# A change to a kernel

A Trainium2 kernel in Tile for eight cores. Each change is traced through the code before it is run; then its result is given, and at the end why.

## The inputs

From the reference program:

~~~python
kernel_name = 'mk_recurrent_d1_jaxref_r4_5c5fb3'
~~~

The reference program's inputs, by name, type and shape, before any split over the cores:

~~~text
L0_attn_x: bfloat16 [32, 512, 256]
L0_attn_x_proj_w: bfloat16 [64, 256]
L0_attn_dt_proj_w: bfloat16 [256, 32]
L0_attn_dt_proj_b: bfloat16 [256]
L0_attn_A_log: bfloat16 [256, 16]
L0_attn_D: bfloat16 [256]
L0_attn_x_proj_b_w: bfloat16 [64, 256]
L0_attn_dt_proj_b_w: bfloat16 [256, 32]
L0_attn_dt_proj_b_b: bfloat16 [256]
L0_attn_A_b_log: bfloat16 [256, 16]
L0_attn_D_b: bfloat16 [256]
L0_ffn_Wp1: bfloat16 [256, 128]
L0_ffn_bp1: bfloat16 [128]
L0_ffn_Wp2: bfloat16 [128, 8]
L0_ffn_bp2: bfloat16 [8]
L0_ffn_W1: bfloat16 [8, 256, 512]
L0_ffn_b1: bfloat16 [8, 512]
L0_ffn_W2: bfloat16 [8, 512, 256]
L0_ffn_b2: bfloat16 [8, 256]
L0_ffn_Wo: bfloat16 [256, 256]
L0_ffn_bo: bfloat16 [256]
~~~

## The kernel

This version passes the check below.

~~~python
import concourse.bass as bass
import concourse.tile as tile
from concourse import mybir
from concourse.kernels.custom_comms.mesh import tile_mesh_allgather_device
F32 = mybir.dt.float32
BF = mybir.dt.bfloat16
ACTF = mybir.ActivationFunctionType
ALU = mybir.AluOpType
ET = mybir.EngineType
NB, L, DI, NS, R = 4, 512, 256, 16, 32
P = "L0_attn_"
Q = "L0_ffn_"
LA = 11
SK = 4
def input_shard_spec():
    return {"L0_attn_x": (("core_a", "core_b", "hbm"), None, None)}
def is_b(b, k, s):
    if b == 0 and k == 0 and s < 2:
        return False
    if b == NB - 1 and k == 1 and s >= NS - SK:
        return False
    return s % 4 != 0
def kernel(tc, ins, outs):
    nc = tc.nc
    x_in, out = ins[P + "x"], outs[0]
    V, S, G, T, SY = nc.vector, nc.scalar, nc.gpsimd, nc.tensor, nc.sync
    from contextlib import ExitStack
    with ExitStack() as st:
        cst = st.enter_context(tc.sbuf_pool(name="cst", bufs=1))
        wk = st.enter_context(tc.sbuf_pool(name="wk", bufs=2))
        hp = st.enter_context(tc.sbuf_pool(name="hp", bufs=5))
        dgp = st.enter_context(tc.sbuf_pool(name="dgp", bufs=4))
        drp = st.enter_context(tc.tile_pool(name="drp", bufs=1, space=bass.MemoryType.DRAM))
        bxp = st.enter_context(tc.psum_pool(name="bxp", bufs=2))
        yp = st.enter_context(tc.psum_pool(name="yp", bufs=1))
        mp = st.enter_context(tc.psum_pool(name="mp", bufs=2))
        st.enter_context(tc.manual_schedule(engines={ET.PE, ET.Activation, ET.DVE, ET.Pool}))
        def ps(shape, dt=F32):
            return mp.tile(shape, dt, name="m", tag="m")
        xs = [cst.tile([128, 4, DI], BF, name="x%d" % b) for b in range(NB)]
        def ldx(b):
            SY.dma_start(out=xs[b][:], in_=x_in[b, :, :].rearrange("(j p) d -> p j d", p=128))
        xl = cst.tile([4, DI], BF, name="xl")
        pw = cst.tile([64, 2, DI], BF, name="pw")
        dtw = cst.tile([128, 2, 2, R], BF, name="dtw")
        al = cst.tile([128, 2, 2, NS], BF, name="al")
        dsm = cst.tile([128, 2, 2, 2], BF, name="dsm")
        wp1 = cst.tile([128, 2, 128], BF, name="wp1")
        wp2 = cst.tile([128, 8], BF, name="wp2")
        bp1 = cst.tile([128, 1], BF, name="bp1")
        bp2 = cst.tile([1, 8], BF, name="bp2")
        wo = cst.tile([128, 2, DI], BF, name="wo")
        bo = cst.tile([1, DI], BF, name="bo")
        names = (("dt_proj_w", "A_log", "D", "dt_proj_b"), ("dt_proj_b_w", "A_b_log", "D_b", "dt_proj_b_b"))
        for q in range(2):
            SY.dma_start(out=xs[0][:, 2 * q:2 * q + 2, :], in_=x_in[0, q * 256:q * 256 + 256, :].rearrange("(j p) d -> p j d", p=128))
        for k, (a, b_, c, d_) in enumerate(names):
            S.dma_start(out=al[:, :, k, :], in_=ins[P + b_][:, :].rearrange("(h p) r -> p h r", p=128))
        G.dma_start(out=pw[:, 0, :], in_=ins[P + "x_proj_w"][:, :])
        S.dma_start(out=dtw[:, :, 0, :], in_=ins[P + names[0][0]][:, :].rearrange("(h p) r -> p h r", p=128))
        G.dma_start(out=pw[:, 1, :], in_=ins[P + "x_proj_b_w"][:, :])
        S.dma_start(out=dtw[:, :, 1, :], in_=ins[P + names[1][0]][:, :].rearrange("(h p) r -> p h r", p=128))
        for k, (a, b_, c, d_) in enumerate(names):
            SY.dma_start(out=dsm[:, 1, k, :], in_=ins[P + d_][:].rearrange("(h p) -> p h", p=128))
        SY.dma_start(out=xl[:], in_=x_in[:, L - 1, :])
        SY.dma_start(out=wp1[:], in_=ins[Q + "Wp1"][:, :].rearrange("(h p) d -> p h d", p=128))
        SY.dma_start(out=bp1[:], in_=ins[Q + "bp1"][:].unsqueeze(1))
        SY.dma_start(out=wp2[:], in_=ins[Q + "Wp2"][:, :])
        SY.dma_start(out=bp2[:], in_=ins[Q + "bp2"][:].unsqueeze(0))
        for k, (a, b_, c, d_) in enumerate(names):
            SY.dma_start(out=dsm[:, 0, k, :], in_=ins[P + c][:].rearrange("(h p) -> p h", p=128))
        for b in range(1, NB):
            ldx(b)
        SY.dma_start(out=wo[:], in_=ins[Q + "Wo"][:, :].rearrange("(h p) d -> p h d", p=128))
        SY.dma_start(out=bo[:], in_=ins[Q + "bo"][:].unsqueeze(0))
        zt = wk.tile([128, 4, 512], BF, name="h1", bufs=1)
        G.memset(zt[:], 0.0)
        img = [drp.tile([16, 65536], BF, name="img%d" % k) for k in range(2)]
        for k in (1, 0):
            for q in range(4):
                SY.dma_start(out=img[k][q * 4:q * 4 + 4, :].rearrange("c (p f) -> p c f", p=128), in_=zt[:])
        ones = cst.tile([128, 128], BF, name="ones")
        ident = cst.tile([128, 128], BF, name="ident")
        identf = cst.tile([4, 4], F32, name="identf")
        mhalf = cst.tile([128, 4], F32, name="mhalf")
        mvx = cst.tile([128, NB + 1, 4, 2], F32, name="mvx")
        rsx = cst.tile([128, NB + 1, 4], F32, name="rsx")
        pre = cst.tile([128, 1], F32, name="pre")
        V.memset(ones[:], 1.0)
        V.memset(mhalf[:], -0.5)
        V.memset(mvx[:], 1.0)
        S.activation(pre[:], mhalf[:, 0:1], ACTF.Exp)
        eps = cst.tile([128, 1], F32, name="eps")
        V.memset(eps[:], 1e-5)
        G.affine_select(out=ident[:], in_=ones[:], pattern=[[1, 128]], compare_op=ALU.is_equal, fill=0.0, base=0, channel_multiplier=-1)
        G.tensor_copy(identf[:], ident[:4, :4])
        at = [cst.tile([128, 1025], BF, name="a%d" % i) for i in range(LA)]
        for t in at:
            G.memset(t[:, 0:1025:512], 0.0)
        def stats(b, js):
            bs = [wk.tile([128, 6], F32, name="bs", bufs=6) for _ in js]
            for q, j in zip(bs, js):
                V.bn_stats(q[:], xs[b][:, j, :])
            for q, j in zip(bs, js):
                V.bn_aggr(mvx[:, b, j, :], q[:])
        def rstd(b, n=4):
            v = wk.tile([128, 4], F32, name="ve")
            V.tensor_scalar(v[:, 0:n], mvx[:, b, 0:n, 1], 1e-5, None, ALU.add)
            G.tensor_tensor(rsx[:, b, 0:n], v[:, 0:n], mhalf[:, 0:n], ALU.pow)
        xn = {}
        def norm(b, j):
            if j == 0:
                xn[b] = wk.tile([128, 4, DI], BF, name="xn", tag="t2", bufs=3)
            V.tensor_scalar(xn[b][:, j, :], xs[b][:, j, :], mvx[:, b, j, 0:1], rsx[:, b, j:j + 1], ALU.subtract, ALU.mult)
        xnT = [cst.tile([128, 2, 512], BF, name="xnT%d" % b) for b in range(NB)]
        def tpose_pe(b):
            m = ps([128, 2, 4, 128], BF)
            for j in range(4):
                for h in range(2):
                    T.transpose(m[:, h, j, :], xn[b][:, j, h * 128:h * 128 + 128], ident[:])
            return m[:].rearrange("p h j t -> p h (j t)")
        Wd = [[cst.tile([128, 2, DI], BF, name="Wd%d%d" % (k, q)) for q in range(2)] for k in range(2)]
        pbT = cst.tile([128, 2, 64], BF, name="pbT")
        BC = [cst.tile([128, 4, 64], BF, name="BC%d" % b) for b in range(NB)]
        de = [[cst.tile([128, 2, 512], F32, name="de%d%d" % (b, k)) for k in range(2)] for b in range(NB)]
        uT = [[cst.tile([128, 4, DI], BF, name="uT%d%d" % (b, k)) for k in range(2)] for b in range(NB)]
        CTd = [drp.tile([32, 512], BF, name="CTd%d" % b) for b in range(NB)]
        dsf = cst.tile([128, 2, 2, 2], F32, name="dsf")
        gt = [cst.tile([128, 4, DI], BF, name="gt%d" % b) for b in range(NB)]
        def bc_pe(b):
            m = ps([128, 4, 64])
            for j in range(4):
                for h in range(2):
                    T.matmul(m[:, j, :], xnT[b][:, h, j * 128:j * 128 + 128], pbT[:, h, :], start=(h == 0), stop=(h == 1))
            return m
        def sp_pe(b, k, h):
            m = ps([128, 512])
            sp_mm(m[:], b, k, h)
            return m
        def sp_mm(o, b, k, h):
            for q in range(2):
                for hi in range(2):
                    T.matmul(o, Wd[k][q][:, hi, h * 128:h * 128 + 128], xnT[b][:, hi, :], start=(q == 0 and hi == 0), stop=(q == 1 and hi == 1))
        def sp_act(m, b, k, h):
            S.activation(de[b][k][:, h, :], m[:], ACTF.Softplus, bias=dsf[:, 1, k, h:h + 1])
        def utr_pe(u):
            m = ps([128, 2, 4, 128], BF)
            for h in range(2):
                for j in range(4):
                    T.transpose(m[:, h, j, :], u[:, h, j * 128:j * 128 + 128], ident[:])
            return m
        def ut_out(b, k):
            return uT[b][k][:].rearrange("p j (h d) -> p h j d", h=2)
        def ct_pe(b):
            m = ps([32, 512])
            for h in range(2):
                T.matmul(m[:], pbT[:, h, 32:64], xnT[b][:, h, :], start=(h == 0), stop=(h == 1))
            return m
        def ct_act(m, b, eng=None):
            ct = wk.tile([32, 512], BF, name="ct")
            if eng is None:
                S.activation(ct[:], m[:], ACTF.Copy)
            else:
                eng.tensor_copy(ct[:], m[:])
            SY.dma_start(out=CTd[b][:], in_=ct[:])
        def warm(n):
            m = ps([128, 4, 128])
            for j in range(n):
                T.matmul(m[:], ones[:], ones[:].unsqueeze(1).to_broadcast([128, 4, 128]), start=(j == 0), stop=(j == n - 1))
        def preload(fn):
            S.activation(pre[:], eps[:, 0:1], fn)
        LR = NB
        aneg = cst.tile([128, 2, 2, NS], F32, name="aneg")
        S.activation(aneg[:], al[:], ACTF.Exp)
        V.tensor_scalar(aneg[:], aneg[:], -1.0, None, ALU.mult)
        preload(ACTF.Sqrt)
        stats(0, (0, 1))
        stats(0, (2, 3))
        warm(9)
        mp_ = ps([128, 2, 2, 32], BF)
        for h in range(2):
            for k in range(2):
                T.transpose(mp_[:, h, k, :], pw[32:64, k, h * 128:h * 128 + 128], ident[32:64, 32:64], tile_position=(32, 0))
        m = ps([32, 2, 2, 128], BF)
        for k in range(2):
            for h in range(2):
                T.transpose(m[:, k, h, :], dtw[:, h, k, :], ident[:])
        dtwT = cst.tile([32, 2, DI], BF, name="dtwT")
        S.activation(dtwT[:].rearrange("p k (h d) -> p k h d", h=2), m[:], ACTF.Copy)
        sd = wk.tile([128, 4], F32, name="ve")
        S.activation(sd[:], mvx[:, 0, :, 1], ACTF.Sqrt, bias=eps[:, 0:1])
        V.reciprocal(rsx[:, 0, :], sd[:])
        for j in range(4):
            norm(0, j)
        mw = bxp.tile([128, 2, 512], F32, name="bx")
        for k in range(2):
            for hi in range(2):
                T.matmul(mw[:, k, hi * DI:hi * DI + DI], pw[0:32, k, hi * 128:hi * 128 + 128], dtwT[:, k, :], start=(hi == 0), stop=(hi == 1))
        S.activation(Wd[0][0][:].rearrange("p a d -> p (a d)"), mw[:, 0, :], ACTF.Copy)
        preload(ACTF.Softplus)
        wp1f = cst.tile([128, 2, 128], F32, name="wp1f")
        bp1f = cst.tile([128, 1], F32, name="bp1f")
        G.tensor_copy(dsf[:, 1], dsm[:, 1])
        G.tensor_copy(wp1f[:], wp1[:])
        G.tensor_copy(bp1f[:], bp1[:])
        V.tensor_tensor(Wd[0][1][:].rearrange("p a d -> p (a d)"), mw[:, 0, :], Wd[0][0][:].rearrange("p a d -> p (a d)"), ALU.subtract)
        warm(5)
        mt = tpose_pe(0)
        S.activation(xnT[0][:, 0, :], mt[:, 0, :], ACTF.Copy)
        V.tensor_copy(xnT[0][:, 1, :], mt[:, 1, :])
        for h in range(2):
            S.activation(pbT[:].rearrange("p h (q k s) -> p h k q s", q=2, k=2)[:, h], mp_[:, h].rearrange("p k (q s) -> p k q s", q=2), ACTF.Copy)
        S.activation(Wd[1][0][:].rearrange("p a d -> p (a d)"), mw[:, 1, :], ACTF.Copy)
        bsl = wk.tile([128, 6], F32, name="bs", bufs=6)
        V.bn_stats(bsl[:4], xl[:])
        V.bn_aggr(mvx[:4, LR, 0, :], bsl[:4])
        rstd(LR, 1)
        V.tensor_tensor(Wd[1][1][:].rearrange("p a d -> p (a d)"), mw[:, 1, :], Wd[1][0][:].rearrange("p a d -> p (a d)"), ALU.subtract)
        xln = cst.tile([4, DI], F32, name="xln")
        V.tensor_scalar(xln[:], xl[:], mvx[:4, LR, 0, 0:1], rsx[:4, LR, 0:1], ALU.subtract, ALU.mult)
        u = wk.tile([128, 2, 512], BF, name="u", tag="t2", bufs=3)
        m0 = bxp.tile([128, 2, 512], F32, name="bx")[:, 0, :]
        sp_mm(m0, 0, 0, 0)
        S.activation(de[0][0][:, 0, :], m0, ACTF.Softplus, bias=dsf[:, 1, 0, 0:1])
        m1 = ps([128, 512])
        sp_mm(m1[:], 0, 0, 1)
        S.activation(de[0][0][:, 1, :], m1[:], ACTF.Softplus, bias=dsf[:, 1, 0, 1:2])
        preload(ACTF.Exp)
        stats(1, (0, 1))
        stats(1, (2, 3))
        rstd(1)
        mb = bc_pe(0)
        V.tensor_copy(BC[0][:], mb[:])
        mc = ct_pe(0)
        for h in range(2):
            V.tensor_tensor(u[:, h], de[0][0][:, h, :], xnT[0][:, h, :], ALU.mult)
            if h == 0:
                ct_act(mc, 0, V)
        mu = utr_pe(u)
        V.tensor_copy(dsf[:, 0], dsm[:, 0])
        dsum = cst.tile([128, 2], F32, name="dsum")
        V.tensor_tensor(dsum[:], dsf[:, 0, 0, :], dsf[:, 0, 1, :], ALU.add)
        diagd = cst.tile([128, 2, 128], BF, name="diagd")
        for h in range(2):
            V.tensor_scalar(diagd[:, h, :], ident[:], dsum[:, h:h + 1], None, ALU.mult)
        for h in range(2):
            V.tensor_copy(ut_out(0, 0)[:, h], mu[:, h])
        gl = cst.tile([128, 4], F32, name="gl")
        xlT = cst.tile([128, 2, 4], F32, name="xlT")
        rt = {"W": {}, "diagd": diagd}
        def early():
            def xt_pe():
                m = ps([128, 2, 4])
                for h in range(2):
                    T.transpose(m[:, h, :], xln[:, h * 128:h * 128 + 128], identf[:])
                return m
            def gl_pe():
                m = ps([128, 4])
                for h in range(2):
                    T.matmul(m[:], wp1f[:, h, :], xlT[:, h, :], start=(h == 0), stop=(h == 1))
                return m
            yield from pipe([(xt_pe, lambda m: S.activation(xlT[:], m[:], ACTF.Copy))])
            yield from held(0, [(gl_pe, lambda m: S.activation(gl[:], m[:], ACTF.Gelu, bias=bp1f[:, 0:1]))]
                            + [(lambda h=h: sp_pe(0, 1, h), lambda m, h=h: sp_act(m, 0, 1, h)) for h in range(2)], 4, 16)
            debt[0] += 1.28
            ready.add(("de", 0, 1))
        def consts():
            wp2f = cst.tile([128, 8], F32, name="wp2f")
            V.tensor_copy(wp2f[:], wp2[:])
            bp2f = cst.tile([1, 8], F32, name="bp2f")
            V.tensor_copy(bp2f[:], bp2[:])
            m = ps([1, 4, 8])
            for b in range(NB):
                T.matmul(m[:, b, :], gl[:, b:b + 1], wp2f[:], start=True, stop=True)
            yield "S"
            lg = cst.tile([1, 4, 8], F32, name="lg")
            V.tensor_tensor(lg[:], m[:], bp2f[:].unsqueeze(1).to_broadcast([1, 4, 8]), ALU.add)
            mx = cst.tile([1, 4, 8], F32, name="mx")
            ix = cst.tile([1, 4, 8], mybir.dt.uint32, name="ix")
            for b in range(NB):
                V.max_with_indices(mx[:, b, :], ix[:, b, :], lg[:, b, :])
            rt["ix"] = ix
            bos = cst.tile([1, DI], BF, name="bos")
            V.tensor_scalar(bos[:], bo[:], 0.3, None, ALU.mult)
            rt["bos"] = bos
            yield "S"
        def wload(b):
            e = nc.sync.value_load(rt["ix"][0:1, b, 0:1], min_val=0, max_val=7)
            w1 = wk.tile([128, 2, 512], BF, name="w1")
            w2 = wk.tile([128, 4, DI], BF, name="w2")
            b1 = cst.tile([128, 4], BF, name="b1_%d" % b)
            b2 = cst.tile([128, 2], BF, name="b2_%d" % b)
            SY.dma_start(out=w1[:], in_=ins[Q + "W1"][bass.ds(e, 1), :, :].rearrange("e (h p) f -> p (e h) f", p=128))
            SY.dma_start(out=w2[:], in_=ins[Q + "W2"][bass.ds(e, 1), :, :].rearrange("e (h p) f -> p (e h) f", p=128))
            SY.dma_start(out=b1[:], in_=ins[Q + "b1"][bass.ds(e, 1), :].rearrange("e (h p) -> p (e h)", p=128))
            SY.dma_start(out=b2[:], in_=ins[Q + "b2"][bass.ds(e, 1), :].rearrange("e (h p) -> p (e h)", p=128))
            b1f = cst.tile([128, 4], F32, name="b1f_%d" % b)
            b2f = cst.tile([128, 2], F32, name="b2f_%d" % b)
            rt["W"][b] = (w1, w2, b1f, b2f, b1, b2)
        hold = [False]
        ready = {("de", 0, 0), ("BC", 0)}
        ffn_up = {}
        pending = []
        def pipe(items):
            for q, (pe, post) in enumerate(items):
                c = pe()
                pending.append(lambda c=c, post=post: post(c))
                yield "S" if q == len(items) - 1 else None
        def ut_items(b, k):
            u = wk.tile([128, 2, 512], BF, name="u", tag="t2", bufs=3)
            G.tensor_tensor(u[:], de[b][k][:], xnT[b][:], ALU.mult)
            return (lambda: utr_pe(u), lambda m: S.activation(ut_out(b, k), m[:], ACTF.Copy))
        def late_u(b, k):
            it = ut_items(b, k)
            yield "S"
            yield "S"
            yield from pipe([it])
        def prep(b):
            if b > 1:
                stats(b, (0, 1))
                yield "S"
                stats(b, (2, 3))
                yield "S"
                rstd(b)
                yield "S"
                yield "S"
            nmr = wk.tile([128, 4], F32, name="nmr")
            V.scalar_tensor_tensor(nmr[:], mvx[:, b, :, 0], -1.0, rsx[:, b, :], ALU.mult, ALU.mult)
            xn[b] = wk.tile([128, 4, DI], BF, name="xn", tag="t2", bufs=3)
            for j in range(4):
                pending.append(lambda j=j: S.activation(xn[b][:, j, :], xs[b][:, j, :], ACTF.Identity, scale=rsx[:, b, j:j + 1], bias=nmr[:, j:j + 1]))
                if j % 2:
                    yield "S"
            yield from tpc(b)
            ready.add(("BC", b))
        def sp_items(b):
            return [(lambda k=k, h=h: sp_pe(b, k, h), lambda m, k=k, h=h: sp_act(m, b, k, h)) for k in range(2) for h in range(2)]
        def background():
            yield from early()
            it = ut_items(0, 1)
            yield from consts()
            yield from pipe([it])
            wload(0)
            for b in range(NB):
                if b < NB - 1:
                    wload(b + 1)
                    yield from prep(b + 1)
                f = ffn(b)
                if b < NB - 1:
                    yield from held(b, sp_items(b + 1), 6 if b else 2)
                    for k in range(2):
                        ready.add(("de", b + 1, k))
                    yield from late_u(b + 1, 0)
                f.send(None)
                yield from held(b, ffn_up[b], 6 if b else 2)
                yield from f
                if b < NB - 1:
                    yield from late_u(b + 1, 1)
        def held(b, items, ahead, top=32):
            while ep[0] < min(cur[0] + ahead, 32 * b + top):
                yield "S"
            print('HOLD', b, cur[0], ep[0])
            hold[0] = True
            debt[0] += 1.28
            yield from pipe(items)
            hold[0] = False
            debt[0] += 1.28
            yield "S"
            print('REL', b, cur[0], ep[0])
        def tpc(b):
            def post(m):
                S.activation(xnT[b][:], m, ACTF.Copy)
            def bcpost(m):
                S.activation(BC[b][:], m[:], ACTF.Copy)
            yield from pipe([(lambda: tpose_pe(b), post)])
            yield from pipe([(lambda: bc_pe(b), bcpost), (lambda: ct_pe(b), lambda m: ct_act(m, b))])
        def ffn(b):
            w1, w2, b1f, b2f, b1, b2 = rt["W"][b]
            G.tensor_copy(b1f[:], b1[:])
            G.tensor_scalar(b2f[:], b2[:], 0.3, 1.0, ALU.mult, ALU.mult)
            h1 = wk.tile([128, 4, 512], BF, name="h1", bufs=1)
            rr = wk.tile([128, 2, 512], BF, name="rr")
            def up(f):
                m = ps([128, 512])
                for h in range(2):
                    T.matmul(m[:], w1[:, h, f * 128:f * 128 + 128], xnT[b][:, h, :], start=(h == 0), stop=(h == 1))
                return m
            def down(q):
                m = ps([128, 512])
                for f in range(4):
                    T.matmul(m[:], w2[:, f, q * 128:q * 128 + 128], h1[:, f, :], start=(f == 0), stop=(f == 3))
                return m
            def gate_pe(i):
                m = ps([128, 2, DI])
                for jj in range(2):
                    j = i * 2 + jj
                    for q in range(2):
                        T.matmul(m[:, jj, :], rr[:, q, j * 128:j * 128 + 128], wo[:, q, :], start=(jj == 0 and q == 0), stop=False)
                    T.matmul(m[:, jj, :], ones[0:1, :], rt["bos"][:], start=False, stop=False)
                    for h in range(2):
                        T.matmul(m[:, jj, h * 128:h * 128 + 128], xnT[b][:, h, j * 128:j * 128 + 128], ident[:], start=False, stop=(jj == 1 and h == 1))
                return m
            tz = {}
            def gate_act(m, i):
                mm = m[:].rearrange("p a d -> p (a d)")
                th = wk.tile([128, 512], BF, name="th", tag="t1", bufs=5)
                S.activation(th[:], mm, ACTF.Tanh, scale=0.5)
                tz[i] = (th, mm)
            def gate_mul(i):
                th, mm = tz[i]
                go = gt[b][:, i * 2:i * 2 + 2, :].rearrange("p a d -> p (a d)")
                V.scalar_tensor_tensor(go, th[:], 1.0, mm, ALU.add, ALU.mult)
            ffn_up[b] = [(lambda f=f: up(f), lambda m, f=f: S.activation(h1[:, f, :], m[:], ACTF.Gelu, bias=b1f[:, f:f + 1])) for f in range(4)]
            yield "S"
            yield from pipe([(lambda q=q: down(q), lambda m, q=q: S.activation(rr[:, q, :], m[:], ACTF.Identity, scale=0.3, bias=b2f[:, q:q + 1])) for q in range(2)])
            yield "S"
            for i in range(2):
                yield from pipe([(lambda i=i: gate_pe(i), lambda m, i=i: gate_act(m, i))])
                yield "S"
                yield "S"
                gate_mul(i)
            ready.add(("gt", b))
            print("GT", b, cur[0], ep[0])
        units = [(b, k, s) for b in range(NB) for k in range(2) for s in range(NS)]
        n = len(units)
        bx_t, h_t, hT_t, pr_t, dgB, dgC, cbt, ys = {}, {}, {}, {}, {}, {}, {}, {}
        ep, cur = [0], [0]
        def exp():
            i = ep[0]
            b, k, s = units[i]
            o = 0 if k else 1
            for h in range(2):
                S.activation(at[i % LA][:, h * 512 + 1:h * 512 + 512], de[b][k][:, h, o:o + 511], ACTF.Exp, scale=aneg[:, h, k, s:s + 1])
            ep[0] += 1
        debt = [0.0]
        def pump(i, lim):
            while ep[0] < n and ep[0] < i + LA and ("de",) + units[ep[0]][:2] in ready:
                if ep[0] > i + 2 and (hold[0] or debt[0] + 1.22 > lim):
                    break
                exp()
                debt[0] += 1.22
        def diag(b, c, d):
            G.affine_select(out=d, in_=BC[b][:, :, c:c + 1].to_broadcast([128, 4, 128]), pattern=[[0, 4], [1, 128]], compare_op=ALU.is_equal, fill=0.0, base=0, channel_multiplier=-1)
        def scatter(b, k):
            assert ("BC", b) in ready
            for j in range(4):
                t = img[k][:]
                dst = bass.AP(tensor=t.tensor, offset=t.offset + j * 128, ap=[[513, 128], [65536, 16]])
                SY.dma_start(out=dst, in_=BC[b][:, j, k * 16:k * 16 + 16])
        def mkB(i):
            if i >= n or i in dgB:
                return
            b, k, s = units[i]
            d = dgp.tile([128, 2, 4, 128], BF, name="dgB", bufs=6)
            if b == 0 and k == 0:
                for q in range(2):
                    diag(b, k * 16 + s + q, d[:, q])
            else:
                SY.dma_start(out=d[:].rearrange("p q j t -> p q (j t)"), in_=img[k][s:s + 2, :].rearrange("q (p f) -> p q f", p=128))
            dgB[i], dgB[i + 1] = d[:, 0], d[:, 1]
        def mkC(i):
            if i < n and not is_b(*units[i]) and i not in dgC:
                b, k, s = units[i]
                dgC[i] = dgp.tile([128, 4, 128], BF, name="dgC", bufs=SK)
                diag(b, 32 + k * 16 + s, dgC[i][:])
        def loadC(i):
            if i >= n or not is_b(*units[i]):
                return
            b, k, s = units[i]
            q = s // 4
            if (b, k, q) not in cbt:
                t = dgp.tile([128, 3, 512], BF, name="cb", bufs=3)
                r0 = k * 16 + 4 * q + 1
                SY.dma_start(out=t[:], in_=CTd[b][r0:r0 + 3, :].unsqueeze(0).to_broadcast([128, 3, 512]))
                cbt[b, k, q] = t
        def bx(i):
            if i >= n:
                return
            b, k, s = units[i]
            m = bxp.tile([128, 2, 512], F32, name="bx")
            bx_t[i] = m
            for h in range(2):
                for j in range(4):
                    T.matmul(m[:, h, j * 128:j * 128 + 128], uT[b][k][:, j, h * 128:h * 128 + 128], dgB[i][:, j, :], start=True, stop=True)
        def scan(i):
            b, k, s = units[i]
            h_t[i] = hp.tile([128, 1024], BF, name="h")
            x = bx_t[i][:].rearrange("p h t -> p (h t)")
            if k:
                V.tensor_tensor_scan(h_t[i][:][:, ::-1], at[i % LA][:, 1:1025][:, ::-1], x[:, ::-1], 0.0, ALU.mult, ALU.add)
            else:
                V.tensor_tensor_scan(h_t[i][:], at[i % LA][:, 0:1024], x, 0.0, ALU.mult, ALU.add)
        def tr(i):
            if is_b(*units[i]):
                return
            hT_t[i] = ps([128, 8, 128], BF)
            for j in range(8):
                T.transpose(hT_t[i][:, j, :], h_t[i][:, j * 128:j * 128 + 128], ident[:])
        def post_b(i):
            b, k, s = units[i]
            if is_b(b, k, s):
                p = hp.tile([128, 2, 512], BF, name="pr", bufs=3)
                c = cbt[b, k, s // 4][:, s % 4 - 1, :]
                G.tensor_tensor(p[:], h_t[i][:].rearrange("p (h t) -> p h t", h=2), c.unsqueeze(1).to_broadcast([128, 2, 512]), ALU.mult)
                pr_t[i] = p
        def post_a(i):
            if not is_b(*units[i]):
                t = hp.tile([128, 2, 4, 128], BF, name="hT", bufs=3)
                S.activation(t[:].rearrange("p h j d -> p (h j) d"), hT_t[i][:], ACTF.Copy)
                hT_t[i] = t
                debt[0] += 0.9
        def yinit(b):
            for q in range(2):
                ys[b, q] = yp.tile([128, 2, DI], F32, name="y%d" % q)
                for jj in range(2):
                    for h in range(2):
                        t0 = (q * 2 + jj) * 128
                        T.matmul(ys[b, q][:, jj, h * 128:h * 128 + 128], xnT[b][:, h, t0:t0 + 128], rt["diagd"][:, h, :], start=(jj == 0 and h == 0), stop=False)
        left = {b: n // NB for b in range(NB)}
        def cm(i):
            b, k, s = units[i]
            if left[b] == n // NB:
                yinit(b)
            left[b] -= 1
            for j in range(4):
                y = ys[b, j // 2][:, j % 2, :]
                stop = (left[b] == 0 and j % 2 == 1)
                if is_b(b, k, s):
                    for h in range(2):
                        T.matmul(y[:, h * 128:h * 128 + 128], pr_t[i][:, h, j * 128:j * 128 + 128], ident[:], start=False, stop=stop and h == 1)
                else:
                    T.matmul(y.rearrange("p (h d) -> p h d", h=2), dgC[i][:, j, :], hT_t[i][:, :, j, :], start=False, stop=stop)
        def final(b, q, eng):
            tmp = wk.tile([128, 512], F32, name="tmp")
            V.scalar_tensor_tensor(tmp[:], ys[b, q][:].rearrange("p a d -> p (a d)"), 0.5, gt[b][:, q * 2:q * 2 + 2, :].rearrange("p a d -> p (a d)"), ALU.mult, ALU.mult)
            og = wk.tile([128, 512], BF, name="og", tag="t1", bufs=5)
            eng.tensor_tensor(og[:], tmp[:], xs[b][:, q * 2:q * 2 + 2, :].rearrange("p a d -> p (a d)"), ALU.add)
            return og
        evs = {}
        def gather(b, q, og):
            ev = wk.tile([128, 8, 512], BF, name="ev")
            tile_mesh_allgather_device(tc, ev[:], og[:], "R p f -> S p R f", replica_groups=[list(range(8))])
            evs[b, q] = ev
        def store(b, q):
            for hf in range(2):
                SY.dma_start(out=out[:, :, :].rearrange("(r q) (j p) d -> q j p r d", q=4, p=128)[b, q * 2 + hf], in_=evs[b, q][:, :, hf * 256:hf * 256 + 256])
        for i in range(0, 4, 2):
            mkB(i)
        mkC(0)
        for i in range(6):
            loadC(i)
        bx(0)
        bx(1)
        bg = background()
        tail = [(i, hf) for hf in (1, 0) for i in range(n - SK, n)]
        bxh_t, hth = {}, {}
        def bxh(t):
            if t >= len(tail):
                return
            i, hf = tail[t]
            b, k, s = units[i]
            m = bxp.tile([128, 2, 512], F32, name="bx")
            bxh_t[t] = m
            for h in range(2):
                for j in (2 * hf, 2 * hf + 1):
                    T.matmul(m[:, h, j * 128:j * 128 + 128], uT[b][k][:, j, h * 128:h * 128 + 128], dgB[i][:, j, :], start=True, stop=True)
        def cmh(t):
            i, hf = tail[t]
            b = NB - 1
            for j in range(2):
                T.matmul(ys[b, hf][:, j, :].rearrange("p (h d) -> p h d", h=2), dgC[i][:, 2 * hf + j, :], hth[t][:, :, j, :], start=False, stop=(i == n - 1 and j == 1))
        post_ops = {}
        fin = {}
        pend = []
        pump(0, 1.3)
        def at_step(i, f):
            post_ops.setdefault(i, []).append(f)
        at_step(2, lambda: scatter(0, 1))
        for b in range(1, NB):
            at_step(32 * b - 12, lambda b=b: scatter(b, 0))
            at_step(32 * b + 2, lambda b=b: scatter(b, 1))
        for i in range(n - SK):
            debt[0] = max(0.0, debt[0] - 2.18)
            cur[0] = i
            for f in post_ops.pop(i, []):
                f()
            for j in range(i // 2 * 2, i + (5 if i < 12 else 9), 2):
                mkB(j)
            mkC(i + 1)
            if i == n - SK - 2:
                for j in range(n - SK, n):
                    mkC(j)
            loadC(i + 6)
            pump(i, 1.9)
            if i:
                post_a(i - 1)
            for f in pending:
                f()
                debt[0] += 0.57
            pending.clear()
            pump(i, 3.0)
            scan(i)
            if i + 2 < n - SK:
                bx(i + 2)
            else:
                bxh(i + 2 - (n - SK))
            tr(i)
            pend.append((i + (3 if is_b(*units[i]) else 2), i))
            for e in [e for e in pend if e[0] <= i]:
                cm(e[1])
                pend.remove(e)
            post_b(i)
            for q in range(0 if i < 1 else 2 if i < 4 or is_b(*units[i]) else 1):
                if next(bg, "S") == "S":
                    break
            b = units[i][0]
            if i % 32 == 31 and b < NB - 1:
                for q in range(2):
                    at_step(i + 5, lambda b=b, q=q: fin.__setitem__((b, q), final(b, q, G)))
                    at_step(i + 9 + 6 * q, lambda b=b, q=q: gather(b, q, fin[b, q]))
                    at_step(i + 12 + 6 * q, lambda b=b, q=q: store(b, q))
        post_a(n - SK - 1)
        for _ in bg:
            raise AssertionError("background work left")
        b = NB - 1
        for t in range(len(tail)):
            i, hf = tail[t]
            lo = hf * 256
            if hf:
                h_t[i] = hp.tile([128, 1024], BF, name="h")
            for h in range(2):
                o = h * 512 + lo
                V.tensor_tensor_scan(h_t[i][:, o:o + 256][:, ::-1], at[i % LA][:, 1 + o:1 + o + 256][:, ::-1], bxh_t[t][:, h, lo:lo + 256][:, ::-1], 0.0 if hf else h_t[i][:, o + 256:o + 257], ALU.mult, ALU.add)
            if t == SK + 1:
                assert not pend
                og1 = final(b, 1, V)
                gather(b, 1, og1)
            bxh(t + 2)
            m = ps([128, 4, 128], BF)
            for h in range(2):
                for j in range(2):
                    o = h * 512 + lo + j * 128
                    T.transpose(m[:, h * 2 + j, :], h_t[i][:, o:o + 128], ident[:])
            ht = hp.tile([128, 2, 4, 128], BF, name="hT", bufs=3)
            S.activation(ht[:, :, 0:2, :], m[:].rearrange("p (h j) d -> p h j d", h=2), ACTF.Copy)
            hth[t] = ht
            if pend and t:
                cm(pend.pop(0)[1])
            if t:
                cmh(t - 1)
        cmh(len(tail) - 1)
        og0 = final(b, 0, V)
        gather(b, 0, og0)
        store(b, 1)
        store(b, 0)
~~~

## The check

Each version is built for the chip and then run in the instruction-level simulator with its race detector on. The run must end, and the outputs must be finite and agree with the reference within bounds. A version can fail by a data race, a semaphore race, a deadlock, NaN or inf, wrong values, a read of memory that it has not written, or a refusal by the build. The simulator fills memory that was never written with NaN and refuses most reads of bytes that still belong to an earlier tile. Tile gives a tile its slot at its first write; tiles of one tag take their slots in the order in which the code first writes them, while other ready work may be reordered; a deadlock over slots is found when the kernel is built. The race detector takes semaphore waits and drains, with what follows from them, as order. Queue order serves between TensorE's matmuls and transposes, except in the row-tile case below; on another engine it does not order a compute instruction's write after an earlier compute instruction's read, whatever the distance. It also counts as data races, when nothing orders them, two engines on one PSUM bank and 32-partition quadrant, reads included; two matmuls from different row tiles of one tiling mode into one bank and quadrant; and two Pool instructions in which different Q7 cores both read or both write the same 16 partitions, the cores being counted from each operand's start partition. A wait on an engine's compute instruction covers its earlier compute instructions. Most reads of SBUF or PSUM bytes last written under another tensor's name are refused, padding included.

## Change 1, to the kernel above

~~~diff
--- before.py
+++ after.py
@@ -51,25 +51,32 @@
         bp2 = cst.tile([1, 8], BF, name="bp2")
         wo = cst.tile([128, 2, DI], BF, name="wo")
         bo = cst.tile([1, DI], BF, name="bo")
+        pre = cst.tile([128, 1], F32, name="pre")
+        one1 = cst.tile([128, 1], F32, name="one1")
+        V.memset(one1[:], 1.0)
+        def preload(fn):
+            S.activation(pre[:], one1[:], fn)
+        preload(ACTF.Exp)
         names = (("dt_proj_w", "A_log", "D", "dt_proj_b"), ("dt_proj_b_w", "A_b_log", "D_b", "dt_proj_b_b"))
+        S.dma_start(out=xl[:], in_=x_in[:, L - 1, :])
         for q in range(2):
             SY.dma_start(out=xs[0][:, 2 * q:2 * q + 2, :], in_=x_in[0, q * 256:q * 256 + 256, :].rearrange("(j p) d -> p j d", p=128))
+        G.dma_start(out=pw[:, 0, :], in_=ins[P + "x_proj_w"][:, :])
         for k, (a, b_, c, d_) in enumerate(names):
             S.dma_start(out=al[:, :, k, :], in_=ins[P + b_][:, :].rearrange("(h p) r -> p h r", p=128))
-        G.dma_start(out=pw[:, 0, :], in_=ins[P + "x_proj_w"][:, :])
-        S.dma_start(out=dtw[:, :, 0, :], in_=ins[P + names[0][0]][:, :].rearrange("(h p) r -> p h r", p=128))
         G.dma_start(out=pw[:, 1, :], in_=ins[P + "x_proj_b_w"][:, :])
-        S.dma_start(out=dtw[:, :, 1, :], in_=ins[P + names[1][0]][:, :].rearrange("(h p) r -> p h r", p=128))
+        for k, (a, b_, c, d_) in enumerate(names):
+            S.dma_start(out=dtw[:, :, k, :], in_=ins[P + a][:, :].rearrange("(h p) r -> p h r", p=128))
+        SY.dma_start(out=wp1[:], in_=ins[Q + "Wp1"][:, :].rearrange("(h p) d -> p h d", p=128))
+        SY.dma_start(out=bp1[:], in_=ins[Q + "bp1"][:].unsqueeze(1))
         for k, (a, b_, c, d_) in enumerate(names):
             SY.dma_start(out=dsm[:, 1, k, :], in_=ins[P + d_][:].rearrange("(h p) -> p h", p=128))
-        SY.dma_start(out=xl[:], in_=x_in[:, L - 1, :])
-        SY.dma_start(out=wp1[:], in_=ins[Q + "Wp1"][:, :].rearrange("(h p) d -> p h d", p=128))
-        SY.dma_start(out=bp1[:], in_=ins[Q + "bp1"][:].unsqueeze(1))
+        ldx(1)
         SY.dma_start(out=wp2[:], in_=ins[Q + "Wp2"][:, :])
         SY.dma_start(out=bp2[:], in_=ins[Q + "bp2"][:].unsqueeze(0))
         for k, (a, b_, c, d_) in enumerate(names):
             SY.dma_start(out=dsm[:, 0, k, :], in_=ins[P + c][:].rearrange("(h p) -> p h", p=128))
-        for b in range(1, NB):
+        for b in range(2, NB):
             ldx(b)
         SY.dma_start(out=wo[:], in_=ins[Q + "Wo"][:, :].rearrange("(h p) d -> p h d", p=128))
         SY.dma_start(out=bo[:], in_=ins[Q + "bo"][:].unsqueeze(0))
@@ -85,13 +92,9 @@
         mhalf = cst.tile([128, 4], F32, name="mhalf")
         mvx = cst.tile([128, NB + 1, 4, 2], F32, name="mvx")
         rsx = cst.tile([128, NB + 1, 4], F32, name="rsx")
-        pre = cst.tile([128, 1], F32, name="pre")
         V.memset(ones[:], 1.0)
         V.memset(mhalf[:], -0.5)
         V.memset(mvx[:], 1.0)
-        S.activation(pre[:], mhalf[:, 0:1], ACTF.Exp)
-        eps = cst.tile([128, 1], F32, name="eps")
-        V.memset(eps[:], 1e-5)
         G.affine_select(out=ident[:], in_=ones[:], pattern=[[1, 128]], compare_op=ALU.is_equal, fill=0.0, base=0, channel_multiplier=-1)
         G.tensor_copy(identf[:], ident[:4, :4])
         at = [cst.tile([128, 1025], BF, name="a%d" % i) for i in range(LA)]
@@ -167,15 +170,21 @@
             m = ps([128, 4, 128])
             for j in range(n):
                 T.matmul(m[:], ones[:], ones[:].unsqueeze(1).to_broadcast([128, 4, 128]), start=(j == 0), stop=(j == n - 1))
-        def preload(fn):
-            S.activation(pre[:], eps[:, 0:1], fn)
         LR = NB
         aneg = cst.tile([128, 2, 2, NS], F32, name="aneg")
         S.activation(aneg[:], al[:], ACTF.Exp)
-        V.tensor_scalar(aneg[:], aneg[:], -1.0, None, ALU.mult)
-        preload(ACTF.Sqrt)
+        preload(ACTF.Gelu)
+        bsl = wk.tile([128, 6], F32, name="bs", bufs=6)
+        V.bn_stats(bsl[:4], xl[:])
+        V.bn_aggr(mvx[:4, LR, 0, :], bsl[:4])
+        rstd(LR, 1)
+        wp1f = cst.tile([128, 2, 128], F32, name="wp1f")
+        bp1f = cst.tile([128, 1], F32, name="bp1f")
         stats(0, (0, 1))
         stats(0, (2, 3))
+        rstd(0)
+        xln = cst.tile([4, DI], F32, name="xln")
+        V.tensor_scalar(xln[:], xl[:], mvx[:4, LR, 0, 0:1], rsx[:4, LR, 0:1], ALU.subtract, ALU.mult)
         warm(9)
         mp_ = ps([128, 2, 2, 32], BF)
         for h in range(2):
@@ -187,83 +196,64 @@
                 T.transpose(m[:, k, h, :], dtw[:, h, k, :], ident[:])
         dtwT = cst.tile([32, 2, DI], BF, name="dtwT")
         S.activation(dtwT[:].rearrange("p k (h d) -> p k h d", h=2), m[:], ACTF.Copy)
-        sd = wk.tile([128, 4], F32, name="ve")
-        S.activation(sd[:], mvx[:, 0, :, 1], ACTF.Sqrt, bias=eps[:, 0:1])
-        V.reciprocal(rsx[:, 0, :], sd[:])
-        for j in range(4):
-            norm(0, j)
+        for h in range(2):
+            S.activation(pbT[:].rearrange("p h (q k s) -> p h k q s", q=2, k=2)[:, h], mp_[:, h].rearrange("p k (q s) -> p k q s", q=2), ACTF.Copy)
+        S.activation(wp1f[:], wp1[:], ACTF.Copy)
+        S.activation(bp1f[:], bp1[:], ACTF.Copy)
+        m = ps([128, 2, 4])
+        for h in range(2):
+            T.transpose(m[:, h, :], xln[:, h * 128:h * 128 + 128], identf[:])
+        xlT = cst.tile([128, 2, 4], F32, name="xlT")
+        S.activation(xlT[:], m[:], ACTF.Copy)
         mw = bxp.tile([128, 2, 512], F32, name="bx")
         for k in range(2):
             for hi in range(2):
                 T.matmul(mw[:, k, hi * DI:hi * DI + DI], pw[0:32, k, hi * 128:hi * 128 + 128], dtwT[:, k, :], start=(hi == 0), stop=(hi == 1))
+        m = ps([128, 4])
+        for h in range(2):
+            T.matmul(m[:], wp1f[:, h, :], xlT[:, h, :], start=(h == 0), stop=(h == 1))
         S.activation(Wd[0][0][:].rearrange("p a d -> p (a d)"), mw[:, 0, :], ACTF.Copy)
+        gl = cst.tile([128, 4], F32, name="gl")
+        S.activation(gl[:], m[:], ACTF.Gelu, bias=bp1f[:, 0:1])
         preload(ACTF.Softplus)
-        wp1f = cst.tile([128, 2, 128], F32, name="wp1f")
-        bp1f = cst.tile([128, 1], F32, name="bp1f")
         G.tensor_copy(dsf[:, 1], dsm[:, 1])
-        G.tensor_copy(wp1f[:], wp1[:])
-        G.tensor_copy(bp1f[:], bp1[:])
+        for j in range(4):
+            norm(0, j)
         V.tensor_tensor(Wd[0][1][:].rearrange("p a d -> p (a d)"), mw[:, 0, :], Wd[0][0][:].rearrange("p a d -> p (a d)"), ALU.subtract)
         warm(5)
         mt = tpose_pe(0)
         S.activation(xnT[0][:, 0, :], mt[:, 0, :], ACTF.Copy)
         V.tensor_copy(xnT[0][:, 1, :], mt[:, 1, :])
-        for h in range(2):
-            S.activation(pbT[:].rearrange("p h (q k s) -> p h k q s", q=2, k=2)[:, h], mp_[:, h].rearrange("p k (q s) -> p k q s", q=2), ACTF.Copy)
         S.activation(Wd[1][0][:].rearrange("p a d -> p (a d)"), mw[:, 1, :], ACTF.Copy)
-        bsl = wk.tile([128, 6], F32, name="bs", bufs=6)
-        V.bn_stats(bsl[:4], xl[:])
-        V.bn_aggr(mvx[:4, LR, 0, :], bsl[:4])
-        rstd(LR, 1)
+        V.tensor_scalar(aneg[:], aneg[:], -1.0, None, ALU.mult)
         V.tensor_tensor(Wd[1][1][:].rearrange("p a d -> p (a d)"), mw[:, 1, :], Wd[1][0][:].rearrange("p a d -> p (a d)"), ALU.subtract)
-        xln = cst.tile([4, DI], F32, name="xln")
-        V.tensor_scalar(xln[:], xl[:], mvx[:4, LR, 0, 0:1], rsx[:4, LR, 0:1], ALU.subtract, ALU.mult)
         u = wk.tile([128, 2, 512], BF, name="u", tag="t2", bufs=3)
         m0 = bxp.tile([128, 2, 512], F32, name="bx")[:, 0, :]
         sp_mm(m0, 0, 0, 0)
         S.activation(de[0][0][:, 0, :], m0, ACTF.Softplus, bias=dsf[:, 1, 0, 0:1])
-        m1 = ps([128, 512])
-        sp_mm(m1[:], 0, 0, 1)
-        S.activation(de[0][0][:, 1, :], m1[:], ACTF.Softplus, bias=dsf[:, 1, 0, 1:2])
+        sp_act(sp_pe(0, 0, 1), 0, 0, 1)
+        mb = bc_pe(0)
+        mc = ct_pe(0)
+        V.tensor_tensor(u[:, 0], de[0][0][:, 0, :], xnT[0][:, 0, :], ALU.mult)
+        V.tensor_copy(BC[0][:], mb[:])
+        V.tensor_tensor(u[:, 1], de[0][0][:, 1, :], xnT[0][:, 1, :], ALU.mult)
+        ct_act(mc, 0, V)
+        sp_act(sp_pe(0, 1, 0), 0, 1, 0)
+        mu = utr_pe(u)
+        for h in range(2):
+            V.tensor_copy(ut_out(0, 0)[:, h], mu[:, h])
+        sp_act(sp_pe(0, 1, 1), 0, 1, 1)
         preload(ACTF.Exp)
-        stats(1, (0, 1))
-        stats(1, (2, 3))
-        rstd(1)
-        mb = bc_pe(0)
-        V.tensor_copy(BC[0][:], mb[:])
-        mc = ct_pe(0)
-        for h in range(2):
-            V.tensor_tensor(u[:, h], de[0][0][:, h, :], xnT[0][:, h, :], ALU.mult)
-            if h == 0:
-                ct_act(mc, 0, V)
-        mu = utr_pe(u)
         V.tensor_copy(dsf[:, 0], dsm[:, 0])
         dsum = cst.tile([128, 2], F32, name="dsum")
         V.tensor_tensor(dsum[:], dsf[:, 0, 0, :], dsf[:, 0, 1, :], ALU.add)
         diagd = cst.tile([128, 2, 128], BF, name="diagd")
         for h in range(2):
             V.tensor_scalar(diagd[:, h, :], ident[:], dsum[:, h:h + 1], None, ALU.mult)
-        for h in range(2):
-            V.tensor_copy(ut_out(0, 0)[:, h], mu[:, h])
-        gl = cst.tile([128, 4], F32, name="gl")
-        xlT = cst.tile([128, 2, 4], F32, name="xlT")
+        stats(1, (0, 1))
+        stats(1, (2, 3))
+        rstd(1)
         rt = {"W": {}, "diagd": diagd}
-        def early():
-            def xt_pe():
-                m = ps([128, 2, 4])
-                for h in range(2):
-                    T.transpose(m[:, h, :], xln[:, h * 128:h * 128 + 128], identf[:])
-                return m
-            def gl_pe():
-                m = ps([128, 4])
-                for h in range(2):
-                    T.matmul(m[:], wp1f[:, h, :], xlT[:, h, :], start=(h == 0), stop=(h == 1))
-                return m
-            yield from pipe([(xt_pe, lambda m: S.activation(xlT[:], m[:], ACTF.Copy))])
-            yield from held(0, [(gl_pe, lambda m: S.activation(gl[:], m[:], ACTF.Gelu, bias=bp1f[:, 0:1]))]
-                            + [(lambda h=h: sp_pe(0, 1, h), lambda m, h=h: sp_act(m, 0, 1, h)) for h in range(2)], 4, 16)
-            debt[0] += 1.28
-            ready.add(("de", 0, 1))
         def consts():
             wp2f = cst.tile([128, 8], F32, name="wp2f")
             V.tensor_copy(wp2f[:], wp2[:])
@@ -298,7 +288,7 @@
             b2f = cst.tile([128, 2], F32, name="b2f_%d" % b)
             rt["W"][b] = (w1, w2, b1f, b2f, b1, b2)
         hold = [False]
-        ready = {("de", 0, 0), ("BC", 0)}
+        ready = {("de", 0), ("BC", 0)}
         ffn_up = {}
         pending = []
         def pipe(items):
@@ -336,28 +326,26 @@
         def sp_items(b):
             return [(lambda k=k, h=h: sp_pe(b, k, h), lambda m, k=k, h=h: sp_act(m, b, k, h)) for k in range(2) for h in range(2)]
         def background():
-            yield from early()
-            it = ut_items(0, 1)
             yield from consts()
-            yield from pipe([it])
             wload(0)
+            ready.add(("BC", 0))
+            yield from late_u(0, 1)
             for b in range(NB):
                 if b < NB - 1:
                     wload(b + 1)
                     yield from prep(b + 1)
                 f = ffn(b)
                 if b < NB - 1:
-                    yield from held(b, sp_items(b + 1), 6 if b else 2)
-                    for k in range(2):
-                        ready.add(("de", b + 1, k))
+                    yield from held(b, sp_items(b + 1), 6 if b else 5)
+                    ready.add(("de", b + 1))
                     yield from late_u(b + 1, 0)
                 f.send(None)
-                yield from held(b, ffn_up[b], 6 if b else 2)
+                yield from held(b, ffn_up[b], 6 if b else 5)
                 yield from f
                 if b < NB - 1:
                     yield from late_u(b + 1, 1)
-        def held(b, items, ahead, top=32):
-            while ep[0] < min(cur[0] + ahead, 32 * b + top):
+        def held(b, items, ahead):
+            while ep[0] < min(cur[0] + ahead, 32 * b + 32):
                 yield "S"
             print('HOLD', b, cur[0], ep[0])
             hold[0] = True
@@ -434,7 +422,7 @@
             ep[0] += 1
         debt = [0.0]
         def pump(i, lim):
-            while ep[0] < n and ep[0] < i + LA and ("de",) + units[ep[0]][:2] in ready:
+            while ep[0] < n and ep[0] < i + LA and ("de", units[ep[0]][0]) in ready:
                 if ep[0] > i + 2 and (hold[0] or debt[0] + 1.22 > lim):
                     break
                 exp()
@@ -617,7 +605,7 @@
             if i % 32 == 31 and b < NB - 1:
                 for q in range(2):
                     at_step(i + 5, lambda b=b, q=q: fin.__setitem__((b, q), final(b, q, G)))
-                    at_step(i + 9 + 6 * q, lambda b=b, q=q: gather(b, q, fin[b, q]))
+                    at_step(i + 7 + 6 * q, lambda b=b, q=q: gather(b, q, fin[b, q]))
                     at_step(i + 12 + 6 * q, lambda b=b, q=q: store(b, q))
         post_a(n - SK - 1)
         for _ in bg:
~~~

### Trace

**Step 1. Hunks in order.**
- DMA hunk: `pre`, a new `one1` (F32 [128,1]) and `preload` move to the front. `xl` goes to the ACT queue, the `dtw`, `wp1`, `bp1` loads are reordered, and `ldx(1)` comes earlier.
- Constants hunk: `eps` and the old `pre` go.
- Head hunk: the `xl` statistics come first, `rstd(0)` replaces Sqrt plus reciprocal, and a Gelu preload is added.
- Projection hunk: `pbT`, `wp1f`, `bp1f`, `xlT`, `gl` are computed up front. `de[0][1]` is computed before the loop. `early()` is removed. Tags `m`, `bx`, `ve`, `bs`, `t2` are touched.
- Background hunks: the `ready` key becomes `("de", b)`, `held` loses `top`, and `ahead` for b=0 becomes 5.
- Pump hunk: it tests the new key.
- Gather hunk: `i + 9` becomes `i + 7`.

**Step 2. Names.** Does any read of `eps` remain? Its readers were `sd` and the old `preload`, and both are gone. `one1` is written by `V.memset(one1[:], 1.0)` before `preload(ACTF.Exp)`; the cross-engine dependency is one that Tile tracks. `xln`, `xlT`, `gl`, `wp1f` and `bp1f` are defined once. `consts` reads `gl`, written by the Gelu activation. `ldx(1)` and `range(2, NB)` cover batches 1 to 3, and the q loop covers batch 0. `one1` has the size of the removed `eps`, so space does not grow.

**Step 3. Statistics.** `rstd(LR, 1)` reads `mvx[:, LR, 0:1, 1]` on 128 partitions, while `bn_aggr` writes 4. The rest holds 1.0 from `V.memset(mvx[:], 1.0)`, which precedes. `rstd(0)` writes all of `rsx[:, 0, 0:4]` on Pool; `norm(0, j)` reads it after. The value is (var+1e-5)^-0.5, the same quantity as 1/sqrt. Tag `bs` has 6 slots: bsl plus four, then four more, each released by its aggr. Tag `ve` has 2; the third user `rstd(1)` waits for Pool's first pow, which depends on nothing later.

**Step 4. Slots of tag `m` (2).** Numbering by first write: 1 warm(9), 2 `mp_`, 3 dtw transposes, 4 xln transposes, 5 gl, 6 warm(5), 7 `mt`, 8 sp(0,0,1), 9 `mb`, 10 `mc`, 11 sp(0,1,0), 12 `mu`, 13 sp(0,1,1).
- 4 takes the slot of 3, released by the `dtwT` copy. On ScalarE this copy precedes the `xlT` copy that reads 4. No cycle.
- 5 takes the slot of 2, released by the `pbT` activations. 6 needs 4, released by `xlT`. 7 needs 5, released by Gelu, which stands before the xnT copy of `mt`.
- 8 follows 6, which has no reader. 9 needs 7, released by the two xnT copies.
- 10 needs 8 (Softplus on ScalarE). 11 needs 9, released by `V.tensor_copy(BC[0][:], mb[:])`. Before that copy VectorE has only `u[:, 0]`, which needs `de[0][0]` h=0 from `m0`, issued earlier.
- 12 needs 10, released by `ct_act(mc, 0, V)`, after `u[:, 1]`, which needs sp 8's Softplus. 13 needs 11, Softplus ahead of it on ScalarE.
So no circular wait arises.

**Step 5. VectorE against PE in the head.** The xln transposes wait for `xln`, before which VectorE has only statistics depending on DMAs and Pool. Pool reaches the pow after memsets and `identf`, which depend only on earlier VectorE memsets. `mw` (tag `bx`) follows on PE and needs `dtwT` only. `m0` takes the second `bx` slot; `bx(0)` waits for `mw`, released by the `Wd[1][1]` subtraction, already issued. No wait points forward.

**Step 6. PSUM pairs.** Are two engines on one bank? `mw[:, 0]` and `mw[:, 1]` are separate 2 KiB banks. ScalarE's copy of bank 0 precedes VectorE's subtraction through `Wd[0][0]`; the same holds for bank 1 and `Wd[1][0]`. For `mt`, the ScalarE and VectorE reads are the unchanged pair, and the page's P10 row says Tile serializes same-bank pairs of two engines within a tensor. Row tiles: `mp_` sits at row 32; its slot's next writer, the gl matmuls, starts only after the ScalarE reads, so they never meet. The gl group has `start` at h=0 only, on its own bank.

**Step 7. `de` before exp.** `pump` now lets exps run to unit 31 on `("de", 0)`. They read `de[0][1]` from unit 16; both `sp_act(..., 0, 1, h)` are emitted before the loop, with `dsf[:, 1]` from Pool earlier. `aneg` is negated on VectorE before the first pump. For b+1 the key is added after `held`, whose `pipe` ends in a `yield "S"` that leaves a step in which `pending` is flushed.

**Step 8. Background trips.** `next` starts at i=1. i=1 takes consts' first part, i=2 the max, i=3 `wload(0)` and Pool's u, i=5 utr, i=6 its post and `prep(1)`. `uT[0][1]` is thus written at step 6 and read first by `bx(16)` at step 14. `prep(1)` runs 6 to 9, and `("BC", 1)` is ready at 10, before `scatter(1, 0)` asserts it at 20. `scatter(0, 1)` at step 2 finds the key in the initial set. `rsx[:, 1]` comes from `rstd(1)` in the head.

**Step 9. Does `held` with 5 finish?** By hand on `debt`: ep is 3 at the start, 4 after i=0, then 5, 6, 8, 9, 10, 11, 12, 13, 14 for i=1..9, 14 at i=10, 16 at i=11. The loop needs 16 at i=11, so HOLD happens at 11. Items go 2, 1, 1 at 11 to 13; release is at 14, and `("de", 1)` at 15, long before ep=32. `late_u(1, 0)` ends at 17. The second hold starts at 19 (ep 24), ends at 22; down at 23; gate multiplications at about 28 and 31. `final(0, q)` at step 36 therefore reads a written `gt[0]`.

**Step 10. Later batches.** Batch 1's `prep(2)` starts near step 34 and `("BC", 2)` near 42, against the assert at 52. Later holds still use 6, capped at 32b+32, so the lead requirement is unchanged. The start is near where the former schedule, delayed by `early()` but with ahead 2, would put it. The exact end of batch 3 before step 124 was not traced trip by trip; a spare of roughly 0.7 units per step supports it.

**Step 11. `t2`, `ev`, gather.** `t2`: xn0, u00, u01, xn1; each slot's readers come before the next writer. The gather at 38 follows `final` at 36; q=1 is at 44. Stores at 43 and 49 follow their gathers, and the two `ev` slots are next claimed at 70. The helper's body is not printed; Tile tracks `og` and `ev`.

**Step 12. Legality.** ScalarE Copy from bf16 SBUF to fp32 SBUF is legal, as are Copy reads of bf16 PSUM. The DMA of `xl` on the ACT queue is plain, without a cast, which the Trainium skill's DMA page assigns to SP or ACT. Pool gets no PSUM operand.

**Step 13. Weighing.** No certain fault was found. The riskiest new access is exp's read of `de[0][1]` under the merged key, closed by `sp_act(sp_pe(0, 1, 1), 0, 1, 1)` ahead of the loop. The remaining doubt is the later background pacing. The forecast is a pass.

Verdict before the run: it passes the check (chance of passing: 86 in 100).

### Result

The version passed the check.

## Why change 1 passed

A near version read memory that it had not written, or went out of bounds:

~~~text
concourse.bass_interp.WorkerFailure: Worker process crashed during simulation: 1 (exit code 1), 2 (exit code 1), 3 (exit code 1), 4 (exit code 1), 5 (exit code 1), 6 (exit code 1), 7 (exit code 1), 8 (exit code 1)
Worker 1 raised RuntimeError: Attempt to read data for sbuf tensor uT10_228 (id: 64) accessed memory that's uninitialized
(The other workers' errors are in this exception's `raised`, and on stderr.)
~~~

From that version to this one (the hunks that bear on the fault; 8 others are left out):

~~~diff
--- before.py
+++ after.py
@@ -245,23 +254,5 @@
         stats(1, (2, 3))
         rstd(1)
-        gl = cst.tile([128, 4], F32, name="gl")
-        xlT = cst.tile([128, 2, 4], F32, name="xlT")
         rt = {"W": {}, "diagd": diagd}
-        def early():
-            def xt_pe():
-                m = ps([128, 2, 4])
-                for h in range(2):
-                    T.transpose(m[:, h, :], xln[:, h * 128:h * 128 + 128], identf[:])
-                return m
-            def gl_pe():
-                m = ps([128, 4])
-                for h in range(2):
-                    T.matmul(m[:], wp1f[:, h, :], xlT[:, h, :], start=(h == 0), stop=(h == 1))
-                return m
-            yield from pipe([(xt_pe, lambda m: S.activation(xlT[:], m[:], ACTF.Copy))])
-            yield from held(0, [(gl_pe, lambda m: S.activation(gl[:], m[:], ACTF.Gelu, bias=bp1f[:, 0:1]))]
-                            + [(lambda h=h: sp_pe(0, 1, h), lambda m, h=h: sp_act(m, 0, 1, h)) for h in range(2)], 6, 16)
-            debt[0] += 1.28
-            ready.add(("de", 0, 1))
         def consts():
             wp2f = cst.tile([128, 8], F32, name="wp2f")
@@ -336,9 +327,8 @@
             return [(lambda k=k, h=h: sp_pe(b, k, h), lambda m, k=k, h=h: sp_act(m, b, k, h)) for k in range(2) for h in range(2)]
         def background():
-            yield from early()
-            it = ut_items(0, 1)
             yield from consts()
-            yield from pipe([it])
             wload(0)
+            ready.add(("BC", 0))
+            yield from late_u(0, 1)
             for b in range(NB):
                 if b < NB - 1:
@@ -346,21 +336,7 @@
                     yield from prep(b + 1)
                 f = ffn(b)
-                if b == 0:
-                    f.send(None)
-                    yield from held(b, sp_items(b + 1) + ffn_up[b], 7)
-                    debt[0] += 1.28
-                    for k in range(2):
-                        ready.add(("de", b + 1, k))
-                    it = ut_items(b + 1, 0)
-                    for q in range(3):
-                        yield next(f)
-                    yield from pipe([it])
-                    yield from f
-                    yield from late_u(b + 1, 1)
-                    continue
                 if b < NB - 1:
                     yield from held(b, sp_items(b + 1), 6 if b else 5)
-                    for k in range(2):
-                        ready.add(("de", b + 1, k))
+                    ready.add(("de", b + 1))
                     yield from late_u(b + 1, 0)
                 f.send(None)
~~~

Each background result must be emitted before the main loop emits its first reader. The place to compare here is `uT[1][0]`: `bx(i + 2)` first reads it for unit 32 at step 30. Tile makes a read wait only for writes that the code emitted before it, so a copy emitted later cannot help an earlier read.

In this version the first hold contains only `sp_items(b + 1)`, four items, and `yield from late_u(b + 1, 0)` follows at once. With `6 if b else 5` the hold starts at step 11, when `ep` is 16. The key is added at 15, the transposes are emitted at 17, and the copy into `uT[1][0]` at 18, twelve steps before the read.

The near version held `sp_items(b + 1) + ffn_up[b]`, eight items, behind a lead of 7. It then took three yields of `f` before `pipe([it])`, and `early()` with its own hold had already delayed the whole background. Its message says `uT10_228` was read uninitialized. That is `uT[1][0]`, so its copy came after its first reader. Counted by hand with the `pump` and `debt` code of the first kernel, that hold starts at step 23 with `ep` at 30, the transposes are emitted at 31 and the copy at 32, while `bx(32)` is emitted at 30. The message itself names no reading instruction. The rule, from the message, is that most reads of memory never written are refused.

On a chip. No chip run of this version is shown, and a pass in the simulator leaves that open.

The trace in hindsight. The forecast was right. Step 9 decided it: recounting `debt` gives the same `ep` values, HOLD at 11, release at 14, and a second hold from 19 to 22 with gate multiplications at 28 and 31. One clause of step 5 is inexact: `mw` needs not `dtwT` only, since its matmuls also read `pw`, but that is a load issued at the start and adds no circular wait. The trace put `late_u(1, 0)` at 17 but never set it against `bx(32)` at step 30, the first read of the tile that the near version's message names; step 8 made that comparison only for `uT[0][1]` and `bx(16)`. Step 10 rested on a guess for batch 3, which it admitted, and step 11 on the unprinted gather helper. The pass settles both for the simulator.

To carry over. When background work in a software pipeline is regrouped or its start condition is raised, count the step at which each tile's write is emitted against the step at which the main loop emits its first read, for every batch.
